# Four-layer residual graph network with attention, relational aggregation and layer normalisation

A Trainium2 kernel in raw Bass, and a series of changes to it. Each change is traced through the code, then its result is given.

The fast path handles `U = 4` graphs per trip of a `Fori` over `T = B // U`, with one set of SBUF buffers per slot `u` and two PSUM banks, `ps_a[u]` and `ps_b[u]`. SP loads and stores, PE transposes and multiplies, the scalar engine copies and exponentiates, the vector engine does masks, normalisation and residuals, and Pool computes the powers, bias sums and a test for adjacency values other than 0 and 1. Each compute engine adds one per step and slot to its own counter (`fast_pe`, `fast_act`, `fast_dve`, `fast_pool`), and `at` turns a step name, trip and slot into the count to wait for. After the loop the vector engine gathers flags in `bad`, PE sums one column over the partitions, and `redo_i` decides whether a general path recomputes every graph.

## The inputs

The reference program's inputs, by name, type and shape:

~~~text
x: float32 [32, 256, 128]
adj: int32 [32, 256, 256]
L0_gnn_W: float32 [128, 128]
L0_gnn_a_src: float32 [128]
L0_gnn_a_dst: float32 [128]
L1_gnn_W: float32 [128, 128]
L1_gnn_a: float32 [256]
L2_gnn_a0: float32 [128, 1]
L2_gnn_a1: float32 [128, 1]
L2_gnn_a2: float32 [128, 1]
L2_gnn_a3: float32 [128, 1]
L2_gnn_bias: float32 [128]
L3_gnn_adj: float32 [1]
L3_gnn_weight: float32 [4, 128, 128]
L3_gnn_bias: float32 [128]
~~~

## The kernel

This version passes the check below.

~~~python
from contextlib import ExitStack
import concourse.bass as bass
from concourse import mybir
P = 128
SLOPE = 0.2
EPS = 1e-5
ALU = mybir.AluOpType
ACT = mybir.ActivationFunctionType
AX = mybir.AxisListType
F32 = mybir.dt.float32
BF16 = mybir.dt.bfloat16
F16 = mybir.dt.float16
BIG = 1e30
UP = 4096.0
LOGIT_CAP = 24.0
I32 = mybir.dt.int32
GEN_PE = ["adjT"]
for _l in "01":
    GEN_PE += [n + _l for n in ("xT", "h", "dst", "pT", "out")]
GEN_PE += ["xT2"] + [f"score{r}" for r in range(4)] + ["out2", "xT3", "xw", "out3"]
GEN_ACT = ["adjT"]
for _l in "01":
    GEN_ACT += [n + _l for n in ("xT", "h", "sum", "exp", "pT")]
GEN_ACT += ["xT2"]
for _r in "0123":
    GEN_ACT += ["score" + _r, "sigmoid" + _r]
GEN_ACT += ["xT3", "xw"]
LN_STEPS = ["res", "stats", "aggr", "var", "norm"]
GEN_DVE = ["adj", "edge", "none0", "none1"]
for _l in "01":
    GEN_DVE += [n + _l for n in ("leaky", "keep", "mask", "max", "negmax", "rinv")] + [n + _l for n in LN_STEPS]
GEN_DVE += ["xTa"]
for _r in "0123":
    GEN_DVE += ["leaky2" + _r, "pick" + _r] + (["sum" + _r] if _r != "0" else [])
GEN_DVE += ["add2"] + [n + "2" for n in LN_STEPS] + ["rel3", "add3"] + [n + "3" for n in LN_STEPS]
GEN_POOL = [f"pow{l}" for l in range(4)]
U = 4
FAST_PE = ["maskT"] + [n + l for l in "01" for n in ("xT", "h", "spread", "out")] + ["xT2", "score", "out2", "agg", "out3"]
FAST_ACT = ["maskT"] + [n + l for l in "01" for n in ("xT", "h", "grow", "factors")] + ["xT2", "sigmoid", "high", "agg"]
FAST_DVE = ["mask", "off"]
for _l in "01":
    FAST_DVE += [n + _l for n in ("dmax", "shift", "weight", "scale", "rinv")] + [n + _l for n in LN_STEPS]
FAST_DVE += ["xTa", "alpha"] + [n + "2" for n in LN_STEPS] + ["low"] + [n + "3" for n in LN_STEPS]
FAST_POOL = ["odd", "odds", "pow0", "pow1", "bias2", "pow2", "bias3", "pow3"]
def at(steps, t, name, u):
    return t * (len(steps) * U) + steps.index(name) * U + u + 1
def done(steps, g, name):
    return g * len(steps) + steps.index(name) + 1
def res_gnn_kernel(nc, x, adj, W0, a_src0, a_dst0, W1, a1, a2_0, a2_1, a2_2, a2_3, bias2, adj3, W3, bias3, out):
    B, N, D = x.shape
    NB = N // P
    R = W3.shape[0]
    assert D == P and NB == 2 and R == 4
    HC = D + 2
    x_blocks = x.rearrange("g (b p) d -> g p b d", p=P)
    out_blocks = out.rearrange("g (b p) d -> g p b d", p=P)
    adj_blocks = adj.rearrange("g (b p) n -> g p b n", p=P)
    with ExitStack() as ctx:
        def sb(name, shape, dt=F32):
            return ctx.enter_context(nc.sbuf_tensor(name, shape, dt))
        def bank(name, shape, dt=F32):
            return ctx.enter_context(nc.psum_tensor(name, shape, dt))
        def sem(name):
            return ctx.enter_context(nc.semaphore(name))
        zero = sb("zero", [P, P])
        ident = sb("ident", [P, P])
        ident_bf = sb("ident_bf", [P, P], BF16)
        minus_half = sb("minus_half", [P, NB])
        w_nat = sb("w_nat", [P, 2, D])
        a_col = sb("a_col", [P, 2, 2])
        a_rep = sb("a_rep", [P, 2, 2, P])
        w_ext = sb("w_ext", [P, 2, HC])
        wd_rep = sb("wd_rep", [P, 2, P])
        a2 = sb("a2", [P, 4])
        w3 = sb("w3", [P, R, D])
        bias = sb("bias", [P, 2, NB, D])
        xg = sb("xg", [P, NB, D])
        adj_i = sb("adj_i", [P, NB, N], I32)
        adj_bf = sb("adj_bf", [P, NB, N], BF16)
        adjT = sb("adjT", [P, NB, N], BF16)
        edge = sb("edge", [P, NB, N])
        none = sb("none", [P, 2, NB, N])
        xT = sb("xT", [P, N])
        xTa = sb("xTa", [P, R, N])
        h = sb("h", [P, NB, HC])
        e = sb("e", [P, NB, N])
        em = sb("em", [P, NB, N])
        mx = sb("mx", [P, NB])
        neg_mx = sb("neg_mx", [P, NB])
        row_sum = sb("row_sum", [P, NB])
        row_inv = sb("row_inv", [P, NB])
        pr = sb("pr", [P, NB, N])
        prT = sb("prT", [P, NB, N])
        sig = sb("sig", [P, NB, N])
        pick = sb("pick", [P, NB, N])
        rel = sb("rel", [P, R, NB, N])
        xw = sb("xw", [P, NB, R * D])
        res = sb("res", [P, NB, D])
        stats = sb("stats", [P, NB, 6])
        mv = sb("mv", [P, NB, 2])
        var_eps = sb("var_eps", [P, NB])
        rstd = sb("rstd", [P, NB])
        wait_carrier = sb("wait_carrier", [P, 1])
        banks = bank("banks", [P, 8, 512])
        ps_a = [banks[:, 2 * u, :] for u in range(U)]
        ps_b = [banks[:, 2 * u + 1, :] for u in range(U)]
        ps_adjT = banks[:, 0, 0:NB * N // 2].bitcast(BF16).rearrange("p (b n) -> p b n", b=NB)
        ps_xT = banks[:, 1, :]
        ps_h = banks[:, 2, :]
        ps_d = banks[:, 3, :]
        ps_p = banks[:, 4, :].rearrange("p (b n) -> p b n", b=NB)
        ps_o = banks[:, 5, :].rearrange("p (b n) -> p b n", n=D)
        ps_xw = banks[:, 6:8, :]
        def each(name, shape, dt=F32):
            return [sb(f"{name}_{u}", shape, dt) for u in range(U)]
        ws_rep = sb("ws_rep", [P, 2, P])
        big_ident = sb("big_ident", [P, P], BF16)
        x_in = each("x_in", [P, NB, D])
        adj_in = each("adj_in", [P, NB, N], I32)
        mask = each("mask", [P, NB, N], BF16)
        maskT = each("maskT", [P, NB, N], BF16)
        off = each("off", [P, NB, N], BF16)
        odd = each("odd", [P, NB, N])
        xs = each("xs", [P, NB, D])
        x_out = each("x_out", [P, NB, D])
        xb = each("xb", [P, NB, D])
        fxT = each("fxT", [P, N])
        fxTa = each("fxTa", [P, N])
        fh = each("fh", [P, NB, HC + 2])
        vals = each("vals", [P, NB, D + 1])
        dmax = each("dmax", [P, 2])
        shift = each("shift", [P, 2 * NB])
        fac = each("fac", [P, 2 * NB])
        grow = each("grow", [P, N])
        wgt = each("wgt", [P, NB, N])
        sg = each("sg", [P, 2, NB, N])
        hi = each("hi", [P, NB, D], F16)
        lo = each("lo", [P, NB, D], F16)
        aggT = each("aggT", [P, N])
        finv = each("finv", [P, NB])
        fres = each("fres", [P, NB, D])
        fstats = each("fstats", [P, NB, 6])
        fmv = each("fmv", [P, NB, 2])
        fvar = each("fvar", [P, NB])
        frstd = each("frstd", [P, NB])
        odd_sum = sb("odd_sum", [P, NB, N])
        logit_max = sb("logit_max", [P, NB, 2])
        logit_min = sb("logit_min", [P, NB, 2])
        row_min = sb("row_min", [P, NB])
        bad = sb("bad", [P, 9])
        ones_col = sb("ones_col", [P, 1])
        redo_f = sb("redo_f", [1, 1])
        redo_i = sb("redo_i", [1, 1], I32)
        weights_in = sem("weights_in")
        fast_adj_in = [sem(f"fast_adj_in_{u}") for u in range(U)]
        fast_x_in = [sem(f"fast_x_in_{u}") for u in range(U)]
        fast_pe = sem("fast_pe")
        fast_act = sem("fast_act")
        fast_dve = sem("fast_dve")
        fast_pool = sem("fast_pool")
        fast_stored = sem("fast_stored")
        met_set = sem("met_set")
        bad_step = sem("bad_step")
        bad_summed = sem("bad_summed")
        redo_set = sem("redo_set")
        zero_set = sem("zero_set")
        ident_set = sem("ident_set")
        ident_bf_set = sem("ident_bf_set")
        a_rep_set = sem("a_rep_set")
        wT_made = sem("wT_made")
        w_ext_set = sem("w_ext_set")
        gen_in = sem("gen_in")
        gen_pe = sem("gen_pe")
        gen_act = sem("gen_act")
        gen_dve = sem("gen_dve")
        gen_pool = sem("gen_pool")
        gen_out = sem("gen_out")
        loads = [
            (w_nat[:, 0, :], W0), (w_nat[:, 1, :], W1),
            (a_col[:, 0, 0:1], a_src0.rearrange("(p a) -> p a", a=1)),
            (a_col[:, 0, 1:2], a_dst0.rearrange("(p a) -> p a", a=1)),
            (a_col[:, 1, 0:1], a1[0:D].rearrange("(p a) -> p a", a=1)),
            (a_col[:, 1, 1:2], a1[D:2 * D].rearrange("(p a) -> p a", a=1)),
            (a2[:, 0:1], a2_0), (a2[:, 1:2], a2_1), (a2[:, 2:3], a2_2), (a2[:, 3:4], a2_3),
            (w3[:, :, :], W3.rearrange("r d o -> d r o")),
        ]
        for k, bb in ((0, bias2), (1, bias3)):
            for b in range(NB):
                loads.append((bias[:, k, b, :], bb.rearrange("(a d) -> a d", a=1).to_broadcast([P, D])))
        WEIGHTS = 16 * (len(loads) - U)
        T = B // U
        block = ctx.enter_context(nc.Block())
        @block.sync
        def _(sp):
            for n, (dst, src) in enumerate(loads):
                sp.dma_start(dst, src).then_inc(weights_in if n < len(loads) - U else fast_stored, 16)
            def fast_load_adj(t, u):
                sp.dma_start(adj_in[u][:, :, :], adj_blocks[t * U + u]).then_inc(fast_adj_in[u], 16)
            def fast_load_x(t, u):
                sp.dma_start(x_in[u][:, :, :], x_blocks[t * U + u]).then_inc(fast_x_in[u], 16)
            def fast_store(t, u):
                sp.wait_ge(fast_dve, at(FAST_DVE, t, "norm3", u))
                sp.dma_start(out_blocks[t * U + u], x_out[u][:, :, :]).then_inc(fast_stored, 16)
            for u in range(U):
                fast_load_adj(0, u)
                fast_load_x(0, u)
            with sp.Fori(0, T - 1) as t:
                for u in range(U):
                    sp.wait_ge(fast_dve, at(FAST_DVE, t, "mask", u))
                    fast_load_adj(t + 1, u)
                for u in range(U):
                    sp.wait_ge(fast_dve, at(FAST_DVE, t, "res0", u))
                    fast_load_x(t + 1, u)
                for u in range(U):
                    fast_store(t, u)
            for u in range(U):
                fast_store(T - 1, u)
            sp.wait_ge(fast_stored, 16 * U * (T + 1))
            sp.wait_ge(redo_set, 1)
            with sp.If(sp.value_load(redo_i[0:1, 0:1], min_val=0, max_val=1)):
                def load(g):
                    sp.dma_start(xg[:, :, :], x_blocks[g]).then_inc(gen_in, 16)
                    sp.dma_start(adj_i[:, :, :], adj_blocks[g]).then_inc(gen_in, 16)
                def store(g):
                    sp.wait_ge(gen_dve, done(GEN_DVE, g, "norm3"))
                    sp.dma_start(out_blocks[g], xg[:, :, :]).then_inc(gen_out, 16)
                load(0)
                with sp.Fori(0, B - 1) as g:
                    store(g)
                    sp.wait_ge(gen_out, g * 16 + 16)
                    load(g + 1)
                store(B - 1)
                sp.wait_ge(gen_out, B * 16)
        @block.gpsimd
        def _(pool):
            nc.gpsimd.memset(zero[:, :], 0.0).then_inc(zero_set, 1)
            nc.gpsimd.memset(minus_half[:, :], -0.5).then_inc(ident_set, 1)
            pool.wait_ge(zero_set, 1)
            nc.gpsimd.affine_select(out=ident[:, :], in_=zero[:, :], compare_op=ALU.not_equal, fill=1.0,
                                    base=0, pattern=[[-1, P]], channel_multiplier=1).then_inc(ident_set, 1)
            nc.gpsimd.memset(odd_sum[:, :, :], 0.0).then_inc(ident_set, 1)
            pool.wait_ge(ident_set, 3)
            with pool.Fori(0, T) as t:
                for u in range(U):
                    pool.wait_ge(fast_dve, at(FAST_DVE, t, "off", u))
                    nc.gpsimd.tensor_tensor(odd[u][:, :, :], maskT[u][:, :, :], off[u][:, :, :], ALU.mult).then_inc(fast_pool, 1)
                for u in range(U):
                    pool.wait_ge(fast_pool, at(FAST_POOL, t, "odds", u) - (1 if u else U))
                    nc.gpsimd.tensor_tensor(odd_sum[:, :, :], odd_sum[:, :, :], odd[u][:, :, :], ALU.add).then_inc(fast_pool, 1)
                for l in range(4):
                    if l >= 2:
                        for u in range(U):
                            pool.wait_ge(fast_dve, at(FAST_DVE, t, f"norm{l - 1}", u))
                            nc.gpsimd.tensor_tensor(xb[u][:, :, :], xs[u][:, :, :], bias[:, l - 2, :, :], ALU.add).then_inc(fast_pool, 1)
                    for u in range(U):
                        pool.wait_ge(fast_dve, at(FAST_DVE, t, f"var{l}", u))
                        nc.gpsimd.tensor_tensor(frstd[u][:, :], fvar[u][:, :], minus_half[:, :], ALU.pow).then_inc(fast_pool, 1)
            pool.wait_ge(redo_set, 1)
            with pool.If(pool.value_load(redo_i[0:1, 0:1], min_val=0, max_val=1)):
                with pool.Fori(0, B) as g:
                    for l in range(4):
                        pool.wait_ge(gen_dve, done(GEN_DVE, g, f"var{l}"))
                        nc.gpsimd.tensor_tensor(rstd[:, :], var_eps[:, :], minus_half[:, :], ALU.pow).then_inc(gen_pool, 1)
        @block.scalar
        def _(act):
            act.wait_ge(met_set, 3 + U)
            with act.Fori(0, T) as t:
                for u in range(U):
                    act.wait_ge(fast_pe, at(FAST_PE, t, "maskT", u))
                    nc.scalar.copy(maskT[u][:, :, :], ps_b[u][:, 0:N].bitcast(BF16).rearrange("p (b n) -> p b n", b=NB)).then_inc(fast_act, 1)
                def copy_xT(l):
                    for u in range(U):
                        act.wait_ge(fast_pe, at(FAST_PE, t, f"xT{l}", u))
                        nc.scalar.copy(fxT[u][:, :], ps_a[u][:, 0:N]).then_inc(fast_act, 1)
                for l in range(2):
                    copy_xT(l)
                    for u in range(U):
                        act.wait_ge(fast_pe, at(FAST_PE, t, f"h{l}", u))
                        nc.scalar.copy(fh[u][:, :, 1:1 + HC], ps_b[u][:, 0:NB * HC].rearrange("p (b c) -> p b c", b=NB)).then_inc(fast_act, 1)
                    for u in range(U):
                        act.wait_ge(fast_pe, at(FAST_PE, t, f"spread{l}", u))
                        act.wait_ge(fast_dve, at(FAST_DVE, t, f"shift{l}", u))
                        nc.scalar.activation(grow[u][:, :], ps_a[u][:, 0:N], ACT.Exp, bias=dmax[u][:, 1:2], scale=1 - SLOPE).then_inc(fast_act, 1)
                    for u in range(U):
                        nc.scalar.activation(fac[u][:, :], shift[u][:, :], ACT.Exp).then_inc(fast_act, 1)
                copy_xT(2)
                for u in range(U):
                    act.wait_ge(fast_pe, at(FAST_PE, t, "score", u))
                    for k, slope in enumerate((1.0, SLOPE)):
                        last = nc.scalar.activation(sg[u][:, k, :, :], ps_a[u].rearrange("p (b n) -> p b n", b=NB), ACT.Sigmoid, scale=slope)
                    last.then_inc(fast_act, 1)
                for u in range(U):
                    act.wait_ge(fast_dve, at(FAST_DVE, t, "norm2", u))
                    nc.scalar.activation(hi[u][:, :, :], xs[u][:, :, :], ACT.Copy, scale=UP).then_inc(fast_act, 1)
                for u in range(U):
                    act.wait_ge(fast_pe, at(FAST_PE, t, "agg", u))
                    nc.scalar.activation(aggT[u][:, :], ps_a[u][:, 0:N], ACT.Copy, scale=1 / UP).then_inc(fast_act, 1)
            act.wait_ge(redo_set, 1)
            with act.If(act.value_load(redo_i[0:1, 0:1], min_val=0, max_val=1)):
                with act.Fori(0, B) as g:
                    act.wait_ge(gen_pe, done(GEN_PE, g, "adjT"))
                    nc.scalar.copy(adjT[:, :, :], ps_adjT[:, :, :]).then_inc(gen_act, 1)
                    for l in range(2):
                        act.wait_ge(gen_pe, done(GEN_PE, g, f"xT{l}"))
                        nc.scalar.copy(xT[:, :], ps_xT[:, 0:N]).then_inc(gen_act, 1)
                        act.wait_ge(gen_pe, done(GEN_PE, g, f"h{l}"))
                        nc.scalar.copy(h[:, :, :], ps_h[:, 0:NB * HC].rearrange("p (b c) -> p b c", b=NB)).then_inc(gen_act, 1)
                        act.wait_ge(gen_pe, done(GEN_PE, g, f"dst{l}"))
                        act.wait_ge(gen_act, done(GEN_ACT, g, f"h{l}"))
                        for b in range(NB):
                            last = nc.scalar.activation(e[:, b, :], ps_d[:, 0:N], ACT.Identity, bias=h[:, b, D:D + 1])
                        last.then_inc(gen_act, 1)
                        act.wait_ge(gen_dve, done(GEN_DVE, g, f"negmax{l}"))
                        for b in range(NB):
                            last = nc.scalar.activation(pr[:, b, :], em[:, b, :], ACT.Exp, bias=neg_mx[:, b:b + 1],
                                                        accum_out=row_sum[:, b:b + 1])
                        last.then_inc(gen_act, 1)
                        act.wait_ge(gen_pe, done(GEN_PE, g, f"pT{l}"))
                        nc.scalar.copy(prT[:, :, :], ps_p[:, :, :]).then_inc(gen_act, 1)
                    act.wait_ge(gen_pe, done(GEN_PE, g, "xT2"))
                    nc.scalar.copy(xT[:, :], ps_xT[:, 0:N]).then_inc(gen_act, 1)
                    for r in range(R):
                        act.wait_ge(gen_pe, done(GEN_PE, g, f"score{r}"))
                        nc.scalar.copy(e[:, :, :], ps_p[:, :, :]).then_inc(gen_act, 1)
                        act.wait_ge(gen_dve, done(GEN_DVE, g, f"leaky2{r}"))
                        if r:
                            act.wait_ge(gen_dve, done(GEN_DVE, g, f"pick{r - 1}"))
                        nc.scalar.activation(sig[:, :, :], em[:, :, :], ACT.Sigmoid).then_inc(gen_act, 1)
                    act.wait_ge(gen_pe, done(GEN_PE, g, "xT3"))
                    nc.scalar.copy(xT[:, :], ps_xT[:, 0:N]).then_inc(gen_act, 1)
                    act.wait_ge(gen_pe, done(GEN_PE, g, "xw"))
                    for b in range(NB):
                        last = nc.scalar.copy(xw[:, b, :], ps_xw[:, b, :])
                    last.then_inc(gen_act, 1)
        @block.vector
        def _(dve):
            dve.wait_ge(ident_set, 2)
            nc.vector.tensor_copy(ident_bf[:, :], ident[:, :]).then_inc(ident_bf_set, 1)
            nc.vector.tensor_scalar(big_ident[:, :], ident[:, :], BIG, None, ALU.mult).then_inc(ident_bf_set, 1)
            nc.vector.memset(ones_col[:, :], 1.0).then_inc(ident_bf_set, 1)
            nc.vector.memset(logit_max[:, :, :], 0.0).then_inc(met_set, 1)
            nc.vector.memset(logit_min[:, :, :], 0.0).then_inc(met_set, 1)
            nc.vector.memset(row_min[:, :], 1.0).then_inc(met_set, 1)
            for u in range(U):
                nc.vector.memset(fh[u][:, :, 0:1], 1.0).then_inc(met_set, 1)
            dve.wait_ge(met_set, 3 + U)
            dve.wait_ge(weights_in, WEIGHTS)
            for l in range(2):
                for k in range(2):
                    nc.vector.tensor_scalar(a_rep[:, l, k, :], zero[:, :], a_col[:, l, k:k + 1], None, ALU.add).then_inc(a_rep_set, 1)
            for l in range(2):
                dve.wait_ge(wT_made, l + 1)
                nc.vector.tensor_copy(w_ext[:, l, :], ps_h[:, 0:HC])
                nc.vector.tensor_copy(ws_rep[:, l, :], ps_h[:, 256:256 + P])
                nc.vector.tensor_copy(wd_rep[:, l, :], ps_h[:, 384:384 + P]).then_inc(w_ext_set, 1)
            def fast_layernorm(t, l):
                dst = x_out if l == 3 else xs
                for u in range(U):
                    dve.wait_ge(fast_dve, at(FAST_DVE, t, f"res{l}", u))
                    for b in range(NB):
                        last = nc.vector.bn_stats(fstats[u][:, b, :], fres[u][:, b, :])
                    last.then_inc(fast_dve, 1)
                dve.wait_ge(fast_dve, at(FAST_DVE, t, f"stats{l}", U - 1))
                nc.vector.memset(wait_carrier[:, :], 0.0)
                for u in range(U):
                    for b in range(NB):
                        last = nc.vector.bn_aggr(fmv[u][:, b, :], fstats[u][:, b, :])
                    last.then_inc(fast_dve, 1)
                for u in range(U):
                    dve.wait_ge(fast_dve, at(FAST_DVE, t, f"aggr{l}", u))
                    nc.vector.tensor_scalar(fvar[u][:, :], fmv[u][:, :, 1], EPS, None, ALU.add).then_inc(fast_dve, 1)
                for u in range(U):
                    dve.wait_ge(fast_pool, at(FAST_POOL, t, f"pow{l}", u))
                    if l == 3:
                        dve.wait_ge(fast_stored, t * (16 * U) + 16 * U)
                    for b in range(NB):
                        last = nc.vector.tensor_scalar(dst[u][:, b, :], fres[u][:, b, :], fmv[u][:, b, 0:1], frstd[u][:, b:b + 1],
                                                       ALU.subtract, ALU.mult)
                    last.then_inc(fast_dve, 1)
            with dve.Fori(0, T) as t:
                for u in range(U):
                    dve.wait_ge(fast_adj_in[u], t * 16 + 16)
                    nc.vector.tensor_copy(mask[u][:, :, :], adj_in[u][:, :, :]).then_inc(fast_dve, 1)
                for u in range(U):
                    dve.wait_ge(fast_act, at(FAST_ACT, t, "maskT", u))
                    nc.vector.tensor_scalar(off[u][:, :, :], maskT[u][:, :, :], -1.0, None, ALU.add).then_inc(fast_dve, 1)
                for l in range(2):
                    x_l = x_in if l == 0 else xs
                    for u in range(U):
                        dve.wait_ge(fast_pe, at(FAST_PE, t, f"spread{l}", u))
                        nc.vector.tensor_reduce(dmax[u][:, 0:1], ps_a[u][:, N:2 * N], AX.X, ALU.max).then_inc(fast_dve, 1)
                    for u in range(U):
                        dve.wait_ge(fast_act, at(FAST_ACT, t, f"h{l}", u))
                        dve.wait_ge(fast_dve, at(FAST_DVE, t, f"dmax{l}", u))
                        nc.vector.tensor_scalar(dmax[u][:, 1:2], dmax[u][:, 0:1], 1 - SLOPE, None, ALU.mult)
                        nc.vector.tensor_scalar(shift[u][:, 0:NB], fh[u][:, :, D + 2], dmax[u][:, 0:1], None, ALU.subtract)
                        nc.vector.tensor_scalar(shift[u][:, NB:2 * NB], fh[u][:, :, D + 2], dmax[u][:, 0:1], SLOPE - 1,
                                                ALU.subtract, ALU.mult)
                        nc.vector.tensor_tensor(logit_max[:, :, :], logit_max[:, :, :], fh[u][:, :, D + 1:D + 3], ALU.max)
                        nc.vector.tensor_tensor(logit_min[:, :, :], logit_min[:, :, :], fh[u][:, :, D + 1:D + 3],
                                                ALU.min).then_inc(fast_dve, 1)
                        dve.wait_ge(fast_dve, at(FAST_DVE, t, f"shift{l}", u))
                    for u in range(U):
                        dve.wait_ge(fast_act, at(FAST_ACT, t, f"factors{l}", u))
                        for c in range(NB):
                            last = nc.vector.scalar_tensor_tensor(out=wgt[u][:, c, :], in0=grow[u][:, :], scalar=fac[u][:, NB + c:NB + c + 1],
                                                                  in1=maskT[u][:, c, :], op0=ALU.max, op1=ALU.mult)
                        last.then_inc(fast_dve, 1)
                    for u in range(U):
                        for c in range(NB):
                            last = nc.vector.tensor_scalar(vals[u][:, c, :], fh[u][:, c, 0:D + 1], fac[u][:, c:c + 1], None, ALU.mult)
                        last.then_inc(fast_dve, 1)
                    for u in range(U):
                        sums = ps_b[u][:, 0:NB * (D + 1)].rearrange("p (b c) -> p b c", b=NB)
                        dve.wait_ge(fast_pe, at(FAST_PE, t, f"out{l}", u))
                        nc.vector.tensor_tensor(row_min[:, :], row_min[:, :], sums[:, :, 0], ALU.min)
                        nc.vector.reciprocal(finv[u][:, :], sums[:, :, 0]).then_inc(fast_dve, 1)
                        dve.wait_ge(fast_dve, at(FAST_DVE, t, f"rinv{l}", u))
                    for u in range(U):
                        sums = ps_b[u][:, 0:NB * (D + 1)].rearrange("p (b c) -> p b c", b=NB)
                        for b in range(NB):
                            last = nc.vector.scalar_tensor_tensor(out=fres[u][:, b, :], in0=sums[:, b, 1:D + 1], scalar=finv[u][:, b:b + 1],
                                                                  in1=x_l[u][:, b, :], op0=ALU.mult, op1=ALU.add)
                        last.then_inc(fast_dve, 1)
                    fast_layernorm(t, l)
                for u in range(U):
                    dve.wait_ge(fast_act, at(FAST_ACT, t, "xT2", u))
                    nc.vector.tensor_scalar(fxTa[u][:, :], fxT[u][:, :], a2[:, 0:1], None, ALU.mult).then_inc(fast_dve, 1)
                for u in range(U):
                    dve.wait_ge(fast_act, at(FAST_ACT, t, "sigmoid", u))
                    nc.vector.tensor_tensor(wgt[u][:, :, :], sg[u][:, 0, :, :], sg[u][:, 1, :, :], ALU.max).then_inc(fast_dve, 1)
                for l in range(2, 4):
                    if l == 3:
                        for u in range(U):
                            dve.wait_ge(fast_act, at(FAST_ACT, t, "high", u))
                            nc.vector.scalar_tensor_tensor(out=lo[u][:, :, :], in0=xs[u][:, :, :], scalar=UP, in1=hi[u][:, :, :],
                                                           op0=ALU.mult, op1=ALU.subtract).then_inc(fast_dve, 1)
                    for u in range(U):
                        dve.wait_ge(fast_pool, at(FAST_POOL, t, f"bias{l}", u))
                        dve.wait_ge(fast_pe, at(FAST_PE, t, f"out{l}", u))
                        nc.vector.tensor_tensor(fres[u][:, :, :], ps_b[u][:, 0:NB * D].rearrange("p (b c) -> p b c", b=NB), xb[u][:, :, :],
                                                ALU.add).then_inc(fast_dve, 1)
                    fast_layernorm(t, l)
            dve.wait_ge(fast_pool, T * len(FAST_POOL) * U)
            dve.wait_ge(fast_dve, T * len(FAST_DVE) * U)
            nc.vector.tensor_reduce(bad[:, 0:1], odd_sum[:, :, :], AX.XY, ALU.max)
            nc.vector.tensor_reduce(bad[:, 1:2], logit_max[:, :, :], AX.XY, ALU.max)
            nc.vector.tensor_reduce(bad[:, 7:8], logit_min[:, :, :], AX.XY, ALU.min)
            nc.vector.tensor_reduce(bad[:, 2:3], row_min[:, :], AX.X, ALU.min).then_inc(bad_step, 1)
            dve.wait_ge(bad_step, 1)
            nc.vector.tensor_scalar(bad[:, 3:4], bad[:, 0:1], 0.0, None, ALU.is_gt)
            nc.vector.tensor_scalar(bad[:, 4:5], bad[:, 1:2], LOGIT_CAP, None, ALU.is_gt)
            nc.vector.tensor_scalar(bad[:, 6:7], bad[:, 7:8], -LOGIT_CAP, None, ALU.is_lt)
            nc.vector.tensor_scalar(bad[:, 5:6], bad[:, 2:3], 0.0, None, ALU.is_le).then_inc(bad_step, 1)
            dve.wait_ge(bad_step, 2)
            nc.vector.tensor_reduce(bad[:, 8:9], bad[:, 3:7], AX.X, ALU.max).then_inc(bad_step, 1)
            dve.wait_ge(bad_summed, 1)
            nc.vector.tensor_scalar(redo_i[:, :], ps_a[0][0:1, 0:1], 0.0, None, ALU.is_gt).then_inc(redo_set, 1)
            def layernorm(g, l, before):
                dve.wait_ge(gen_dve, done(GEN_DVE, g, before))
                for b in range(NB):
                    last = nc.vector.bn_stats(stats[:, b, :], res[:, b, :])
                last.then_inc(gen_dve, 1)
                dve.wait_ge(gen_dve, done(GEN_DVE, g, f"stats{l}"))
                nc.vector.memset(wait_carrier[:, :], 0.0)
                for b in range(NB):
                    last = nc.vector.bn_aggr(mv[:, b, :], stats[:, b, :])
                last.then_inc(gen_dve, 1)
                dve.wait_ge(gen_dve, done(GEN_DVE, g, f"aggr{l}"))
                nc.vector.tensor_scalar(var_eps[:, :], mv[:, :, 1], EPS, None, ALU.add).then_inc(gen_dve, 1)
                dve.wait_ge(gen_pool, done(GEN_POOL, g, f"pow{l}"))
                for b in range(NB):
                    last = nc.vector.tensor_scalar(xg[:, b, :], res[:, b, :], mv[:, b, 0:1], rstd[:, b:b + 1],
                                                   ALU.subtract, ALU.mult)
                last.then_inc(gen_dve, 1)
            dve.wait_ge(redo_set, 1)
            with dve.If(dve.value_load(redo_i[0:1, 0:1], min_val=0, max_val=1)):
                with dve.Fori(0, B) as g:
                    dve.wait_ge(gen_in, g * 32 + 32)
                    nc.vector.tensor_copy(adj_bf[:, :, :], adj_i[:, :, :]).then_inc(gen_dve, 1)
                    dve.wait_ge(gen_dve, done(GEN_DVE, g, "adj"))
                    nc.vector.tensor_scalar(edge[:, :, :], adj_bf[:, :, :], 0.0, None, ALU.not_equal).then_inc(gen_dve, 1)
                    dve.wait_ge(gen_dve, done(GEN_DVE, g, "edge"))
                    for l, neg in ((0, 1e9), (1, 9e15)):
                        nc.vector.tensor_scalar(none[:, l, :, :], edge[:, :, :], -1.0, neg, ALU.add, ALU.mult).then_inc(gen_dve, 1)
                    for l in range(2):
                        dve.wait_ge(gen_act, done(GEN_ACT, g, f"sum{l}"))
                        nc.vector.scalar_tensor_tensor(out=em[:, :, :], in0=e[:, :, :], scalar=SLOPE, in1=e[:, :, :],
                                                       op0=ALU.mult, op1=ALU.max).then_inc(gen_dve, 1)
                        dve.wait_ge(gen_dve, done(GEN_DVE, g, f"leaky{l}"))
                        nc.vector.tensor_tensor(em[:, :, :], em[:, :, :], edge[:, :, :], ALU.mult).then_inc(gen_dve, 1)
                        dve.wait_ge(gen_dve, done(GEN_DVE, g, f"keep{l}"))
                        nc.vector.tensor_tensor(em[:, :, :], em[:, :, :], none[:, l, :, :], ALU.add).then_inc(gen_dve, 1)
                        dve.wait_ge(gen_dve, done(GEN_DVE, g, f"mask{l}"))
                        nc.vector.tensor_reduce(mx[:, :], em[:, :, :], AX.X, ALU.max).then_inc(gen_dve, 1)
                        dve.wait_ge(gen_dve, done(GEN_DVE, g, f"max{l}"))
                        nc.vector.tensor_scalar(neg_mx[:, :], mx[:, :], -1.0, None, ALU.mult).then_inc(gen_dve, 1)
                        dve.wait_ge(gen_act, done(GEN_ACT, g, f"exp{l}"))
                        nc.vector.reciprocal(row_inv[:, :], row_sum[:, :]).then_inc(gen_dve, 1)
                        dve.wait_ge(gen_dve, done(GEN_DVE, g, f"rinv{l}"))
                        dve.wait_ge(gen_pe, done(GEN_PE, g, f"out{l}"))
                        for b in range(NB):
                            last = nc.vector.scalar_tensor_tensor(out=res[:, b, :], in0=ps_o[:, b, :], scalar=row_inv[:, b:b + 1],
                                                                  in1=xg[:, b, :], op0=ALU.mult, op1=ALU.add)
                        last.then_inc(gen_dve, 1)
                        layernorm(g, l, f"res{l}")
                    dve.wait_ge(gen_act, done(GEN_ACT, g, "xT2"))
                    for r in range(R):
                        last = nc.vector.tensor_scalar(xTa[:, r, :], xT[:, :], a2[:, r:r + 1], None, ALU.mult)
                    last.then_inc(gen_dve, 1)
                    for r in range(R):
                        dve.wait_ge(gen_act, done(GEN_ACT, g, f"score{r}"))
                        nc.vector.scalar_tensor_tensor(out=em[:, :, :], in0=e[:, :, :], scalar=SLOPE, in1=e[:, :, :],
                                                       op0=ALU.mult, op1=ALU.max).then_inc(gen_dve, 1)
                        dve.wait_ge(gen_act, done(GEN_ACT, g, f"sigmoid{r}"))
                        if r >= 2:
                            dve.wait_ge(gen_dve, done(GEN_DVE, g, f"sum{r - 1}"))
                        nc.vector.scalar_tensor_tensor(out=(pick if r else prT)[:, :, :], in0=adjT[:, :, :], scalar=float(r + 1),
                                                       in1=sig[:, :, :], op0=ALU.is_equal, op1=ALU.mult).then_inc(gen_dve, 1)
                        if r:
                            dve.wait_ge(gen_dve, done(GEN_DVE, g, f"pick{r}"))
                            nc.vector.tensor_tensor(prT[:, :, :], prT[:, :, :], pick[:, :, :], ALU.add).then_inc(gen_dve, 1)
                    for l in (2, 3):
                        if l == 3:
                            for r in range(R):
                                last = nc.vector.tensor_scalar(rel[:, r, :, :], adjT[:, :, :], float(r + 1), None, ALU.is_equal)
                            last.then_inc(gen_dve, 1)
                        dve.wait_ge(gen_pe, done(GEN_PE, g, f"out{l}"))
                        nc.vector.tensor_tensor(res[:, :, :], ps_o[:, 0:NB, :], xg[:, :, :], ALU.add).then_inc(gen_dve, 1)
                        dve.wait_ge(gen_dve, done(GEN_DVE, g, f"add{l}"))
                        nc.vector.tensor_tensor(res[:, :, :], res[:, :, :], bias[:, l - 2, :, :], ALU.add).then_inc(gen_dve, 1)
                        layernorm(g, l, f"res{l}")
        @block.tensor
        def _(pe):
            pe.wait_ge(ident_set, 2)
            pe.wait_ge(ident_bf_set, 3)
            pe.wait_ge(a_rep_set, 4)
            for l in range(2):
                if l:
                    pe.wait_ge(w_ext_set, l)
                nc.tensor.transpose(ps_h[:, 0:D], w_nat[:, l, :], ident[:, :])
                nc.tensor.matmul(ps_h[:, D:D + 2], w_nat[:, l, :], a_col[:, l, :], start=True, stop=True)
                nc.tensor.matmul(ps_h[:, 256:384], w_nat[:, l, :], a_rep[:, l, 0, :], start=True, stop=True)
                nc.tensor.matmul(ps_h[:, 384:512], w_nat[:, l, :], a_rep[:, l, 1, :], start=True, stop=True).then_inc(wT_made, 1)
            pe.wait_ge(w_ext_set, 2)
            def fast_xT(t, l):
                for u in range(U):
                    x_l = x_in if l == 0 else xs
                    if l:
                        pe.wait_ge(fast_dve, at(FAST_DVE, t, f"norm{l - 1}", u))
                    else:
                        pe.wait_ge(fast_x_in[u], t * 16 + 16)
                    for b in range(NB):
                        last = nc.tensor.transpose(ps_a[u][:, b * P:(b + 1) * P], x_l[u][:, b, :], ident[:, :])
                    last.then_inc(fast_pe, 1)
            with pe.Fori(0, T) as t:
                for u in range(U):
                    view = ps_b[u][:, 0:N].bitcast(BF16).rearrange("p (b n) -> p b n", b=NB)
                    pe.wait_ge(fast_dve, at(FAST_DVE, t, "mask", u))
                    for c in range(NB):
                        for b in range(NB):
                            last = nc.tensor.transpose(view[:, c, b * P:(b + 1) * P], mask[u][:, b, c * P:(c + 1) * P], ident_bf[:, :])
                    last.then_inc(fast_pe, 1)
                for l in range(2):
                    fast_xT(t, l)
                    for u in range(U):
                        pe.wait_ge(fast_act, at(FAST_ACT, t, f"xT{l}", u))
                        for b in range(NB):
                            last = nc.tensor.matmul(ps_b[u][:, b * HC:(b + 1) * HC], fxT[u][:, b * P:(b + 1) * P], w_ext[:, l, :],
                                                    start=True, stop=True)
                        last.then_inc(fast_pe, 1)
                    for u in range(U):
                        nc.tensor.matmul(ps_a[u][:, 0:N], ws_rep[:, l, :], fxT[u][:, :], start=True, stop=True)
                        nc.tensor.matmul(ps_a[u][:, N:2 * N], wd_rep[:, l, :], fxT[u][:, :], start=True, stop=True).then_inc(fast_pe, 1)
                    for u in range(U):
                        pe.wait_ge(fast_dve, at(FAST_DVE, t, f"scale{l}", u))
                        for b in range(NB):
                            for c in range(NB):
                                last = nc.tensor.matmul(ps_b[u][:, b * (D + 1):(b + 1) * (D + 1)], wgt[u][:, c, b * P:(b + 1) * P],
                                                        vals[u][:, c, :], start=c == 0, stop=c == NB - 1)
                        last.then_inc(fast_pe, 1)
                fast_xT(t, 2)
                for u in range(U):
                    pe.wait_ge(fast_dve, at(FAST_DVE, t, "xTa", u))
                    for c in range(NB):
                        nc.tensor.matmul(ps_a[u][:, c * N:(c + 1) * N], fxTa[u][:, c * P:(c + 1) * P], fxT[u][:, :], start=True, stop=False)
                        last = nc.tensor.matmul(ps_a[u][:, c * N:(c + 1) * N], big_ident[:, :], off[u][:, c, :], start=False, stop=True)
                    last.then_inc(fast_pe, 1)
                for u in range(U):
                    pe.wait_ge(fast_dve, at(FAST_DVE, t, "alpha", u))
                    for b in range(NB):
                        for c in range(NB):
                            last = nc.tensor.matmul(ps_b[u][:, b * D:(b + 1) * D], wgt[u][:, c, b * P:(b + 1) * P], xs[u][:, c, :],
                                                    start=c == 0, stop=c == NB - 1)
                    last.then_inc(fast_pe, 1)
                for u in range(U):
                    pe.wait_ge(fast_dve, at(FAST_DVE, t, "low", u))
                    for c in range(NB):
                        for part in (hi, lo):
                            last = nc.tensor.matmul(ps_a[u][:, 0:N], part[u][:, c, :], maskT[u][:, c, :],
                                                    start=c == 0 and part is hi, stop=c == NB - 1 and part is lo)
                    last.then_inc(fast_pe, 1)
                for u in range(U):
                    pe.wait_ge(fast_act, at(FAST_ACT, t, "agg", u))
                    for b in range(NB):
                        last = nc.tensor.matmul(ps_b[u][:, b * D:(b + 1) * D], aggT[u][:, b * P:(b + 1) * P], w3[:, 0, :], start=True, stop=True)
                    last.then_inc(fast_pe, 1)
            pe.wait_ge(bad_step, 3)
            nc.tensor.matmul(ps_a[0][0:1, 0:1], bad[:, 8:9], ones_col[:, :], start=True, stop=True).then_inc(bad_summed, 1)
            def transpose_x(g, l):
                if l:
                    pe.wait_ge(gen_dve, done(GEN_DVE, g, f"norm{l - 1}"))
                for b in range(NB):
                    last = nc.tensor.transpose(ps_xT[:, b * P:(b + 1) * P], xg[:, b, :], ident[:, :])
                last.then_inc(gen_pe, 1)
                pe.wait_ge(gen_act, done(GEN_ACT, g, f"xT{l}"))
            def aggregate(values):
                for b in range(NB):
                    for c in range(NB):
                        last = nc.tensor.matmul(ps_o[:, b, :], prT[:, c, b * P:(b + 1) * P], values[:, c, 0:D],
                                                start=c == 0, stop=c == NB - 1)
                last.then_inc(gen_pe, 1)
            pe.wait_ge(redo_set, 1)
            with pe.If(pe.value_load(redo_i[0:1, 0:1], min_val=0, max_val=1)):
                with pe.Fori(0, B) as g:
                    pe.wait_ge(gen_in, g * 32 + 32)
                    pe.wait_ge(gen_dve, done(GEN_DVE, g, "adj"))
                    for c in range(NB):
                        for b in range(NB):
                            last = nc.tensor.transpose(ps_adjT[:, c, b * P:(b + 1) * P], adj_bf[:, b, c * P:(c + 1) * P], ident_bf[:, :])
                    last.then_inc(gen_pe, 1)
                    for l in range(2):
                        transpose_x(g, l)
                        for b in range(NB):
                            last = nc.tensor.matmul(ps_h[:, b * HC:(b + 1) * HC], xT[:, b * P:(b + 1) * P], w_ext[:, l, :],
                                                    start=True, stop=True)
                        last.then_inc(gen_pe, 1)
                        nc.tensor.matmul(ps_d[:, 0:N], wd_rep[:, l, :], xT[:, :], start=True, stop=True).then_inc(gen_pe, 1)
                        pe.wait_ge(gen_act, done(GEN_ACT, g, f"exp{l}"))
                        for c in range(NB):
                            for b in range(NB):
                                last = nc.tensor.transpose(ps_p[:, c, b * P:(b + 1) * P], pr[:, b, c * P:(c + 1) * P], ident[:, :])
                        last.then_inc(gen_pe, 1)
                        pe.wait_ge(gen_act, done(GEN_ACT, g, f"pT{l}"))
                        aggregate(h)
                    transpose_x(g, 2)
                    pe.wait_ge(gen_dve, done(GEN_DVE, g, "xTa"))
                    for r in range(R):
                        if r:
                            pe.wait_ge(gen_act, done(GEN_ACT, g, f"score{r - 1}"))
                        for c in range(NB):
                            last = nc.tensor.matmul(ps_p[:, c, :], xTa[:, r, c * P:(c + 1) * P], xT[:, :], start=True, stop=True)
                        last.then_inc(gen_pe, 1)
                    pe.wait_ge(gen_dve, done(GEN_DVE, g, "sum3"))
                    aggregate(xg)
                    transpose_x(g, 3)
                    for b in range(NB):
                        last = nc.tensor.matmul(ps_xw[:, b, :], xT[:, b * P:(b + 1) * P], w3[:, :, :].rearrange("p r d -> p (r d)"),
                                                start=True, stop=True)
                    last.then_inc(gen_pe, 1)
                    pe.wait_ge(gen_act, done(GEN_ACT, g, "xw"))
                    pe.wait_ge(gen_dve, done(GEN_DVE, g, "rel3"))
                    for b in range(NB):
                        for r in range(R):
                            for c in range(NB):
                                last = nc.tensor.matmul(ps_o[:, b, :], rel[:, r, c, b * P:(b + 1) * P], xw[:, c, r * D:(r + 1) * D],
                                                        start=r == 0 and c == 0, stop=r == R - 1 and c == NB - 1)
                    last.then_inc(gen_pe, 1)
_INS = ["x", "adj", "L0_gnn_W", "L0_gnn_a_src", "L0_gnn_a_dst", "L1_gnn_W", "L1_gnn_a", "L2_gnn_a0", "L2_gnn_a1",
        "L2_gnn_a2", "L2_gnn_a3", "L2_gnn_bias", "L3_gnn_adj", "L3_gnn_weight", "L3_gnn_bias"]
def kernel(**inputs):
    import numpy as np
    import concourse.bacc as bacc
    from concourse.bass_utils import run_bass_kernel_spmd
    nc = bacc.Bacc("TRN2", target_bir_lowering=False, num_devices=1)
    arrays, args = {}, []
    for name in _INS:
        a = np.ascontiguousarray(inputs[name])
        arrays[f"in_{name}"] = a
        args.append(nc.dram_tensor(f"in_{name}", a.shape, mybir.dt.from_np(a.dtype), kind="ExternalInput").ap())
    shape = np.shape(inputs["x"])
    args.append(nc.dram_tensor("out", shape, F32, kind="ExternalOutput").ap())
    res_gnn_kernel(nc, *args)
    r = run_bass_kernel_spmd(nc, [arrays], core_ids=[0])
    return r.results[0]["out"]
~~~

## The check

Each version is built for the chip and then run in the instruction-level simulator with its race detector on. The run must end, and the outputs must be finite and agree with the reference within bounds. A version can fail by a data race (a PSUM bank conflict among them), a semaphore race, a deadlock, NaN or inf, wrong values, a read of memory that it has not written, or a refusal by the build. The simulator fills memory that was never written with NaN and refuses most reads of bytes that still belong to an earlier tile.

## Change 1, to the kernel above

~~~diff
--- before.py
+++ after.py
@@ -13,6 +13,7 @@
 BIG = 1e30
 UP = 4096.0
 LOGIT_CAP = 24.0
+TINY = 1e-30
 I32 = mybir.dt.int32
 GEN_PE = ["adjT"]
 for _l in "01":
@@ -37,11 +38,11 @@
 U = 4
 FAST_PE = ["maskT"] + [n + l for l in "01" for n in ("xT", "h", "spread", "out")] + ["xT2", "score", "out2", "agg", "out3"]
 FAST_ACT = ["maskT"] + [n + l for l in "01" for n in ("xT", "h", "grow", "factors")] + ["xT2", "sigmoid", "high", "agg"]
-FAST_DVE = ["mask", "off"]
+FAST_DVE = ["raw", "mask", "off"]
 for _l in "01":
-    FAST_DVE += [n + _l for n in ("dmax", "shift", "weight", "scale", "rinv")] + [n + _l for n in LN_STEPS]
+    FAST_DVE += [n + _l for n in ("dmax", "shift", "weight", "scale", "rsum", "rinv")] + [n + _l for n in LN_STEPS]
 FAST_DVE += ["xTa", "alpha"] + [n + "2" for n in LN_STEPS] + ["low"] + [n + "3" for n in LN_STEPS]
-FAST_POOL = ["odd", "odds", "pow0", "pow1", "bias2", "pow2", "bias3", "pow3"]
+FAST_POOL = ["odd", "odd_sq", "odds", "pow0", "pow1", "bias2", "pow2", "bias3", "pow3"]
 def at(steps, t, name, u):
     return t * (len(steps) * U) + steps.index(name) * U + u + 1
 def done(steps, g, name):
@@ -117,10 +118,12 @@
         big_ident = sb("big_ident", [P, P], BF16)
         x_in = each("x_in", [P, NB, D])
         adj_in = each("adj_in", [P, NB, N], I32)
+        raw = each("raw", [P, NB, N], BF16)
         mask = each("mask", [P, NB, N], BF16)
         maskT = each("maskT", [P, NB, N], BF16)
         off = each("off", [P, NB, N], BF16)
         odd = each("odd", [P, NB, N])
+        odd_sq = each("odd_sq", [P, NB, N])
         xs = each("xs", [P, NB, D])
         x_out = each("x_out", [P, NB, D])
         xb = each("xb", [P, NB, D])
@@ -137,6 +140,7 @@
         hi = each("hi", [P, NB, D], F16)
         lo = each("lo", [P, NB, D], F16)
         aggT = each("aggT", [P, N])
+        frow = each("frow", [P, NB])
         finv = each("finv", [P, NB])
         fres = each("fres", [P, NB, D])
         fstats = each("fstats", [P, NB, 6])
@@ -160,6 +164,7 @@
         fast_pool = sem("fast_pool")
         fast_stored = sem("fast_stored")
         met_set = sem("met_set")
+        row_min_step = sem("row_min_step")
         bad_step = sem("bad_step")
         bad_summed = sem("bad_summed")
         redo_set = sem("redo_set")
@@ -242,11 +247,14 @@
             pool.wait_ge(ident_set, 3)
             with pool.Fori(0, T) as t:
                 for u in range(U):
-                    pool.wait_ge(fast_dve, at(FAST_DVE, t, "off", u))
-                    nc.gpsimd.tensor_tensor(odd[u][:, :, :], maskT[u][:, :, :], off[u][:, :, :], ALU.mult).then_inc(fast_pool, 1)
+                    pool.wait_ge(fast_dve, at(FAST_DVE, t, "mask", u))
+                    nc.gpsimd.tensor_tensor(odd[u][:, :, :], raw[u][:, :, :], mask[u][:, :, :], ALU.subtract).then_inc(fast_pool, 1)
+                for u in range(U):
+                    pool.wait_ge(fast_pool, at(FAST_POOL, t, "odd", u))
+                    nc.gpsimd.tensor_tensor(odd_sq[u][:, :, :], odd[u][:, :, :], odd[u][:, :, :], ALU.mult).then_inc(fast_pool, 1)
                 for u in range(U):
                     pool.wait_ge(fast_pool, at(FAST_POOL, t, "odds", u) - (1 if u else U))
-                    nc.gpsimd.tensor_tensor(odd_sum[:, :, :], odd_sum[:, :, :], odd[u][:, :, :], ALU.add).then_inc(fast_pool, 1)
+                    nc.gpsimd.tensor_tensor(odd_sum[:, :, :], odd_sum[:, :, :], odd_sq[u][:, :, :], ALU.add).then_inc(fast_pool, 1)
                 for l in range(4):
                     if l >= 2:
                         for u in range(U):
@@ -380,7 +388,10 @@
             with dve.Fori(0, T) as t:
                 for u in range(U):
                     dve.wait_ge(fast_adj_in[u], t * 16 + 16)
-                    nc.vector.tensor_copy(mask[u][:, :, :], adj_in[u][:, :, :]).then_inc(fast_dve, 1)
+                    nc.vector.tensor_copy(raw[u][:, :, :], adj_in[u][:, :, :]).then_inc(fast_dve, 1)
+                for u in range(U):
+                    dve.wait_ge(fast_dve, at(FAST_DVE, t, "raw", u))
+                    nc.vector.tensor_scalar(mask[u][:, :, :], raw[u][:, :, :], 0.0, None, ALU.not_equal).then_inc(fast_dve, 1)
                 for u in range(U):
                     dve.wait_ge(fast_act, at(FAST_ACT, t, "maskT", u))
                     nc.vector.tensor_scalar(off[u][:, :, :], maskT[u][:, :, :], -1.0, None, ALU.add).then_inc(fast_dve, 1)
@@ -413,9 +424,14 @@
                     for u in range(U):
                         sums = ps_b[u][:, 0:NB * (D + 1)].rearrange("p (b c) -> p b c", b=NB)
                         dve.wait_ge(fast_pe, at(FAST_PE, t, f"out{l}", u))
-                        nc.vector.tensor_tensor(row_min[:, :], row_min[:, :], sums[:, :, 0], ALU.min)
-                        nc.vector.reciprocal(finv[u][:, :], sums[:, :, 0]).then_inc(fast_dve, 1)
-                        dve.wait_ge(fast_dve, at(FAST_DVE, t, f"rinv{l}", u))
+                        nc.vector.tensor_scalar(frow[u][:, :], sums[:, :, 0], TINY, None, ALU.max).then_inc(fast_dve, 1)
+                    for u in range(U):
+                        dve.wait_ge(fast_dve, at(FAST_DVE, t, f"rsum{l}", u))
+                        nc.vector.reciprocal(finv[u][:, :], frow[u][:, :]).then_inc(fast_dve, 1)
+                    for u in range(U):
+                        nc.vector.tensor_tensor(row_min[:, :], row_min[:, :], frow[u][:, :], ALU.min).then_inc(row_min_step, 1)
+                        dve.wait_ge(row_min_step, t * (2 * U) + l * U + u + 1)
+                    dve.wait_ge(fast_dve, at(FAST_DVE, t, f"rinv{l}", U - 1))
                     for u in range(U):
                         sums = ps_b[u][:, 0:NB * (D + 1)].rearrange("p (b c) -> p b c", b=NB)
                         for b in range(NB):
@@ -451,7 +467,7 @@
             nc.vector.tensor_scalar(bad[:, 3:4], bad[:, 0:1], 0.0, None, ALU.is_gt)
             nc.vector.tensor_scalar(bad[:, 4:5], bad[:, 1:2], LOGIT_CAP, None, ALU.is_gt)
             nc.vector.tensor_scalar(bad[:, 6:7], bad[:, 7:8], -LOGIT_CAP, None, ALU.is_lt)
-            nc.vector.tensor_scalar(bad[:, 5:6], bad[:, 2:3], 0.0, None, ALU.is_le).then_inc(bad_step, 1)
+            nc.vector.tensor_scalar(bad[:, 5:6], bad[:, 2:3], TINY, None, ALU.is_le).then_inc(bad_step, 1)
             dve.wait_ge(bad_step, 2)
             nc.vector.tensor_reduce(bad[:, 8:9], bad[:, 3:7], AX.X, ALU.max).then_inc(bad_step, 1)
             dve.wait_ge(bad_summed, 1)
~~~

The change adds a `raw` copy of the adjacency, derives `mask` by `not_equal`, sums squared differences into `odd_sum`, and clamps row sums at `TINY` in `frow` before `reciprocal`. Two things are to be checked: whether every Pool read of `raw`, `mask`, `odd` and `odd_sq` waits for its writer under the new step counts, and whether `row_min` updates are ordered by `row_min_step` and flag clamped rows.

`FAST_DVE` now has 38 names, and a vector trip emits 38 × 4 = 152 increments in list order. Pool's wait for `mask` is `152t + 5 + u`, and each `mask[u]` follows a wait for `raw[u]`, so both operands are written. `FAST_POOL` has 9 names, 36 increments a trip. `odd_sq` waits for `36t + u + 1`, its own `odd`; the first `odds` waits for `36t + 5`, the first `odd_sq`; later ones wait for `36t + 8 + u`, every increment issued so far. The Trainium skill, "GPSIMD Engine Reference", has each core finish its share before starting the next instruction, so completions keep order. Vector rewrites `raw` and `mask` only after waiting for `pow3`.

Each `row_min` update adds one to `row_min_step`, eight per trip. Vector then waits for `t * (2 * U) + l * U + u + 1`, the count that includes it, before the next update reads `row_min`. A clamped row leaves `frow` at `TINY` and a finite reciprocal; the minimum keeps that value, and `is_le` against `TINY` sets `bad[:, 5:6]`.

Verdict: it passes the check.

Result: the version passed the check.

## Change 2, to the kernel above

~~~diff
--- before.py
+++ after.py
@@ -13,6 +13,7 @@
 BIG = 1e30
 UP = 4096.0
 LOGIT_CAP = 24.0
+TINY = 1e-30
 I32 = mybir.dt.int32
 GEN_PE = ["adjT"]
 for _l in "01":
@@ -34,16 +35,21 @@
     GEN_DVE += ["leaky2" + _r, "pick" + _r] + (["sum" + _r] if _r != "0" else [])
 GEN_DVE += ["add2"] + [n + "2" for n in LN_STEPS] + ["rel3", "add3"] + [n + "3" for n in LN_STEPS]
 GEN_POOL = [f"pow{l}" for l in range(4)]
-U = 4
+U = 8
+H = U // 2
 FAST_PE = ["maskT"] + [n + l for l in "01" for n in ("xT", "h", "spread", "out")] + ["xT2", "score", "out2", "agg", "out3"]
 FAST_ACT = ["maskT"] + [n + l for l in "01" for n in ("xT", "h", "grow", "factors")] + ["xT2", "sigmoid", "high", "agg"]
-FAST_DVE = ["mask", "off"]
+FAST_DVE = ["raw", "mask", "off"]
 for _l in "01":
-    FAST_DVE += [n + _l for n in ("dmax", "shift", "weight", "scale", "rinv")] + [n + _l for n in LN_STEPS]
+    FAST_DVE += [n + _l for n in ("dmax", "shift", "weight", "scale", "rsum", "rinv")] + [n + _l for n in LN_STEPS]
 FAST_DVE += ["xTa", "alpha"] + [n + "2" for n in LN_STEPS] + ["low"] + [n + "3" for n in LN_STEPS]
-FAST_POOL = ["odd", "odds", "pow0", "pow1", "bias2", "pow2", "bias3", "pow3"]
+FAST_POOL = ["odd", "odd_sq", "odds", "pow0", "pow1", "bias2", "pow2", "bias3", "pow3"]
+HALVES = tuple(n + l for n in ("factors", "shift", "rsum", "rinv", "var", "pow") for l in "0123")
+def total(steps):
+    return sum(2 if n in HALVES else U for n in steps)
 def at(steps, t, name, u):
-    return t * (len(steps) * U) + steps.index(name) * U + u + 1
+    before = total(steps[:steps.index(name)])
+    return t * total(steps) + before + (u // H if name in HALVES else u) + 1
 def done(steps, g, name):
     return g * len(steps) + steps.index(name) + 1
 def res_gnn_kernel(nc, x, adj, W0, a_src0, a_dst0, W1, a1, a2_0, a2_1, a2_2, a2_3, bias2, adj3, W3, bias3, out):
@@ -65,7 +71,7 @@
         zero = sb("zero", [P, P])
         ident = sb("ident", [P, P])
         ident_bf = sb("ident_bf", [P, P], BF16)
-        minus_half = sb("minus_half", [P, NB])
+        minus_half = sb("minus_half", [P, H, NB])
         w_nat = sb("w_nat", [P, 2, D])
         a_col = sb("a_col", [P, 2, 2])
         a_rep = sb("a_rep", [P, 2, 2, P])
~~~

The change sets `U` to 8, adds `H`, `TINY`, new step names and a `HALVES` rule in `at`, and reshapes `minus_half` to three dimensions. Two things are to be checked: whether the increments the engine bodies emit match the step lists and the counts `at` returns, and whether `ps_a` and `ps_b`, indexed for every `u`, stay within the eight banks of `banks`.

With `U = 8` the vector body opens a trip with eight `mask` copies, each adding one to `fast_dve`, and then waits on `fast_act` for `maskT`. The new list puts `raw` first, so `at(FAST_DVE, 0, "mask", 0)` is 8 + 0 + 1 = 9. PE would wait for 9 with 8 delivered, the scalar engine would wait for PE's `maskT`, and vector would wait for the scalar engine. The counts disagree, and that circle would close in the first trip. It needs a program that runs, though.

`banks` is allocated as `[P, 8, 512]`, so its middle index runs from 0 to 7. `ps_a = [banks[:, 2 * u, :] for u in range(U)]` takes 0, 2, 4 and 6 for the first four slots, and at `u = 4` it asks for 2 × 4 = 8, one past the last bank. Eight slots with two banks each need 16. This line executes while the tensors are being declared, before any engine body is traced, so construction stops here and the wrong counts are never reached.

Verdict: the build refuses it.

Result: the version was refused by the build.

~~~text
IndexError: index 8 for dimension 1 is out of range [0, 8) for [128, 8, 512]. Note bass does not support negative indexing.
  line 689, in kernel: res_gnn_kernel(nc, *args)
  line 111, in res_gnn_kernel: ps_a = [banks[:, 2 * u, :] for u in range(U)]
~~~

## Change 3, to the kernel above

~~~diff
--- before.py
+++ after.py
@@ -152,8 +152,8 @@
         redo_f = sb("redo_f", [1, 1])
         redo_i = sb("redo_i", [1, 1], I32)
         weights_in = sem("weights_in")
-        fast_adj_in = [sem(f"fast_adj_in_{u}") for u in range(U)]
-        fast_x_in = [sem(f"fast_x_in_{u}") for u in range(U)]
+        fast_adj_in = sem("fast_adj_in")
+        fast_x_in = sem("fast_x_in")
         fast_pe = sem("fast_pe")
         fast_act = sem("fast_act")
         fast_dve = sem("fast_dve")
@@ -195,9 +195,9 @@
             for n, (dst, src) in enumerate(loads):
                 sp.dma_start(dst, src).then_inc(weights_in if n < len(loads) - U else fast_stored, 16)
             def fast_load_adj(t, u):
-                sp.dma_start(adj_in[u][:, :, :], adj_blocks[t * U + u]).then_inc(fast_adj_in[u], 16)
+                sp.dma_start(adj_in[u][:, :, :], adj_blocks[t * U + u]).then_inc(fast_adj_in, 16)
             def fast_load_x(t, u):
-                sp.dma_start(x_in[u][:, :, :], x_blocks[t * U + u]).then_inc(fast_x_in[u], 16)
+                sp.dma_start(x_in[u][:, :, :], x_blocks[t * U + u]).then_inc(fast_x_in, 16)
             def fast_store(t, u):
                 sp.wait_ge(fast_dve, at(FAST_DVE, t, "norm3", u))
                 sp.dma_start(out_blocks[t * U + u], x_out[u][:, :, :]).then_inc(fast_stored, 16)
@@ -379,7 +379,7 @@
                     last.then_inc(fast_dve, 1)
             with dve.Fori(0, T) as t:
                 for u in range(U):
-                    dve.wait_ge(fast_adj_in[u], t * 16 + 16)
+                    dve.wait_ge(fast_adj_in, (t * U + u) * 16 + 16)
                     nc.vector.tensor_copy(mask[u][:, :, :], adj_in[u][:, :, :]).then_inc(fast_dve, 1)
                 for u in range(U):
                     dve.wait_ge(fast_act, at(FAST_ACT, t, "maskT", u))
@@ -549,7 +549,7 @@
                     if l:
                         pe.wait_ge(fast_dve, at(FAST_DVE, t, f"norm{l - 1}", u))
                     else:
-                        pe.wait_ge(fast_x_in[u], t * 16 + 16)
+                        pe.wait_ge(fast_x_in, (t * U + u) * 16 + 16)
                     for b in range(NB):
                         last = nc.tensor.transpose(ps_a[u][:, b * P:(b + 1) * P], x_l[u][:, b, :], ident[:, :])
                     last.then_inc(fast_pe, 1)
~~~

The change replaces the per-slot lists `fast_adj_in` and `fast_x_in` with one semaphore each, and the waits now count all loads across slots and iterations. Two things are to be checked: whether `fast_adj_in` reaching its count implies that `adj_in[u]` has fully landed before the `mask` copy, and whether `fast_x_in` reaching its count implies the same for `x_in[u]` before `fast_xT` transposes it.

SP issues `fast_load_adj(0, u)` and `fast_load_x(0, u)` for all four slots with no wait between them, so four adjacency transfers of 128 partitions are in flight, each adding 16 to the same `fast_adj_in`. For `t = 0`, `u = 0` vector waits for `(0 * 4 + 0) * 16 + 16 = 16`. The Trainium skill, "DMA: Bandwidth & Descriptors", states that a 128-partition transfer runs on 16 engines, each posting +1 when its own share lands, and that completion is not in issue order. Four engines finished in each of the four transfers give 16, with twelve shares of slot 0's transfer still to land. The count does not say whose bytes arrived, so `tensor_copy(mask[u][:, :, :], adj_in[u][:, :, :])` can read `adj_in[0]` while it is still being filled.

`fast_x_in` has the same arithmetic: PE waits for 16 with four x transfers adding to it. PE reaches that wait only after the `maskT` transposes, which themselves need `mask`, so the adjacency wait is met first. On the chip the copy could take stale adjacency data too.

Verdict: it fails with a semaphore race.

Result: the version failed with a semaphore race.

~~~text
SemaphoreRace: DVE (I-845) waits for semaphore $101 fast_adj_in >= 16, which can be met by SP (I-67) (incremented it to 16) and also by SP (I-73) (incremented it to 64): on hardware the wait may pass after either.
~~~
